# A change to a kernel

A Trainium2 kernel in raw Bass. Each change is traced through the code before it is run; then its result is given, and at the end why.

## The inputs

From the reference program:

~~~python
kernel_name = 'mk_rec_standalone_d1_rec_r8_7a23cd'
~~~

The reference program's inputs, by name, type and shape:

~~~text
r_dense_inputs: float32 [2048, 13]
r_sparse_inputs: int32 [2048, 26]
L0_rec_emb_tables: float32 [26, 12500, 64]
L0_rec_bot_W0: float32 [13, 512]
L0_rec_bot_b0: float32 [512]
L0_rec_bot_g0: float32 [512]
L0_rec_bot_beta0: float32 [512]
L0_rec_bot_W1: float32 [512, 256]
L0_rec_bot_b1: float32 [256]
L0_rec_bot_g1: float32 [256]
L0_rec_bot_beta1: float32 [256]
L0_rec_bot_W2: float32 [256, 64]
L0_rec_bot_b2: float32 [64]
L0_rec_bot_g2: float32 [64]
L0_rec_bot_beta2: float32 [64]
L0_rec_top_W0: float32 [415, 512]
L0_rec_top_b0: float32 [512]
L0_rec_top_g0: float32 [512]
L0_rec_top_beta0: float32 [512]
L0_rec_top_W1: float32 [512, 256]
L0_rec_top_b1: float32 [256]
L0_rec_top_g1: float32 [256]
L0_rec_top_beta1: float32 [256]
L0_rec_top_W2: float32 [256, 1]
L0_rec_top_b2: float32 [1]
L0_rec_top_g2: float32 [1]
L0_rec_top_beta2: float32 [1]
~~~

## The kernel

This version passes the check below. Parts that the changes do not touch are left out, as marked.

~~~python
from contextlib import ExitStack
import concourse.bass as bass
from concourse import mybir
F32 = mybir.dt.float32
F32R = mybir.dt.float32r
I32 = mybir.dt.int32
U32 = mybir.dt.uint32
ALU = mybir.AluOpType
ACT = mybir.ActivationFunctionType
P = 128
B = 2048
NF = 26
V = NF + 1
D = 64
VOCAB = 12500
DENSE = 13
H0, H1 = 512, 256
K0, K1 = H0 // P, H1 // P
EPS = 1e-5
QUAD = 32
NQ = P // QUAD
ZC = 7
UNIT = P // 2
PARTS = B // (2 * UNIT)
SLOTS = 3
LOOPS = (PARTS - 1) // SLOTS
LAST = PARTS - 1
LAST_SLOT = LAST % SLOTS
LAST_GROUPS = ((0, 8), (8, 12), (12, 13))
HALF = H0 // 2
TP = NF // 2
GROUP = 4
GROUPS = -(-TP // GROUP)
RX = UNIT // NQ
ZM = NF
CHUNK = 512
CHUNKS = B // CHUNK
CU = CHUNK // UNIT
PW = NF
FIRST_COLS = slice(0, SLOTS * PW)
LATER_COLS = slice(SLOTS * PW, PARTS * PW)
PARAMS = {}
# ... lines 43 to 47 left out
NPARAM = sum(w for _, w in PARAMS.values())
def group_pairs(g):
    return range(g * GROUP, min((g + 1) * GROUP, TP))
def quadrant_columns(q):
    return min(ZC, NF - ZC * q)
def rec_program(nc, idx, table, dense_t, params, identity, bw0, bw1, bw2, tw0x, twx, tw1, out):
    ctx = ExitStack()
    with ctx:
        def sb(name, shape, dt=F32):
            return ctx.enter_context(nc.sbuf_tensor(name, shape, dt))
        def ps(name, shape):
            return ctx.enter_context(nc.psum_tensor(name, shape, F32))
        def sem(name):
            return ctx.enter_context(nc.semaphore(name))
# ... lines 62 to 67 left out
        emb = sb("emb", [P, SLOTS, TP, 2, D])
        emb_last = emb[:, LAST_SLOT, :, :, :].rearrange("p k h d -> p (k h d)").rearrange(
            "p (h k d) -> p h k d", h=2, k=TP)
        TT = sb("TT", [P, 2, UNIT, V])
        Zs = sb("Zs", [P, ZC, 2 * UNIT])
        pre0 = sb("pre0", [P, 2, HALF])
        x_all = sb("x_all", [P, B])
        h0_block = sb("h0_block", [P, 2, CHUNK])
        h0_part = h0_block[:, 0, :].rearrange("p (k b) -> p k b", k=K0)
        hidden0 = {"hi": sb("hidden0_hi", [P, K0, B], F32R), "lo": sb("hidden0_lo", [P, K0, B], F32R)}
# ... lines 78 to 80 left out
        ident = sb("ident", [P, P])
        bw0_sb = sb("bw0_sb", [DENSE, H0])
        w1_sb = {"bot": sb("bw1_sb", [P, K0, H1]), "top": sb("tw1_sb", [P, K0, H1])}
        w1_scaled = {"hi": sb("w1_hi", [P, K0, H1], F32R), "lo": sb("w1_lo", [P, K0, H1], F32R)}
        bw2_sb = sb("bw2_sb", [P, K1, 2 * D])
        w2_scaled = sb("w2_scaled", [P, K1, 2 * D])
        tw0_sb = sb("tw0_sb", [P, ZC, H0])
        twx_sb = sb("twx_sb", [P, H0])
        stats = {("bot", 0): sb("stats_b0", [P, K0, CHUNKS, 6]), ("bot", 1): sb("stats_b1", [P, K1, CHUNKS, 6]),
                 ("bot", 2): sb("stats_b2", [P, 1, CHUNKS, 6]), ("top", 0): sb("stats_t0", [P, K0, PARTS, 6]),
                 ("top", 1): sb("stats_t1", [P, K1, CHUNKS, 6])}
# ... lines 92 to 103 left out
        logits = sb("logits", [P, CHUNK])
        logit_sum = sb("logit_sum", [P, 1])
        neg_mean = sb("neg_mean", [P, 1])
        logit_sq = sb("logit_sq", [P, CHUNK])
        sq_sum = sb("sq_sum", [P, 1])
        prob = sb("prob", [P, UNIT, CU])
        tr_bank = [ps("tr_bank%d" % k, [P, GROUP * P]) for k in range(2)]
        z_bank = [ps("z_bank%d" % k, [P, 512]) for k in range(2)]
        l0_bank = [ps("l0_bank%d" % k, [P, 512]) for k in range(K0)]
        last_tr_bank = [tr_bank[0], tr_bank[1], z_bank[1]]
        out_bank = [bank[:, :] for bank in l0_bank]
        small = tr_bank[1]
# ... lines 116 to 123 left out
        cleared = sem("cleared")
# ... lines 125 to 127 left out
        landed = [[sem("landed%d_%d" % (s, g)) for g in range(GROUPS)] for s in range(SLOTS)]
        landed_last = [[sem("landed_last%d_%d" % (h, g)) for g in range(len(LAST_GROUPS))] for h in range(2)]
        transposed = sem("transposed")
        tt_written = sem("tt_written")
        tt_x_written = sem("tt_x_written")
        z_started = sem("z_started")
        z_done = sem("z_done")
        z_taken_v = sem("z_taken_v")
        z_taken_a = sem("z_taken_a")
        l0_done = sem("l0_done")
        l0_relu = sem("l0_relu")
        top0_stats = sem("top0_stats")
        h0_hi = sem("h0_hi")
        h0_f32 = sem("h0_f32")
        h0_lo = {net: sem("h0_lo_" + net) for net in ("bot", "top")}
# ... lines 143 to 177 left out
        stored = sem("stored")
        def p_col(net, what, layer):
            at, width = PARAMS[net, what, layer]
            return par[:, at:at + width]
        def layer_width(net, layer):
            return PARAMS[net, "b", layer][1]
        def take_z(copy, bank, h, quadrants, x0=0, x1=RX):
            for j in quadrants:
                src = bank[QUAD * j:QUAD * j + V, x0 * ZM:x1 * ZM].rearrange("p (x c) -> p x c", c=ZM)
                for q in range(NQ):
                    w = quadrant_columns(q)
                    dst = Zs[QUAD * q:QUAD * q + V, 0:w, :].rearrange(
                        "p c (h x j) -> p h x j c", h=2, j=NQ)[:, h, x0:x1, j, :]
                    last = copy(dst, src[:, :, ZC * q:ZC * q + w])
            return last
        def last_blocks(g):
            k0, k1 = LAST_GROUPS[g]
            return [(k, min(k + 2, k1)) for k in range(k0, k1, 2)]
        def last_tt(copy, h, g, f):
            nb, n0 = len(last_blocks(g)), 2 * LAST_GROUPS[g][0]
            src = last_tr_bank[g][f * D:(f + 1) * D, 0:nb * P].rearrange("p (j e b) -> p j e b", j=nb, e=2)
            if g == len(LAST_GROUPS) - 1:
                return copy(TT[0:D, h, :, n0:n0 + 2].rearrange("p b e -> p e b"), src[:, 0, :, :])
            dst = TT[0:D, h, :, n0:n0 + 4 * nb].rearrange("p b (j n) -> p j n b", n=4)
            return copy(dst[:, :, 2 * f:2 * f + 2, :], src)
        def upper_copies(n):
            return n - n // len(LAST_GROUPS)
        def last_columns(h):
            return slice(LAST * 2 * UNIT + h * UNIT, LAST * 2 * UNIT + (h + 1) * UNIT)
        def act_copy(dst, src):
            return nc.scalar.activation(dst, src, ACT.Copy)
        block = ctx.enter_context(nc.Block())
        @block.sync
        def _(sp):
            sp.dma_start(idx_raw[:, FIRST_COLS], idx[:, FIRST_COLS]).then_inc(first_idx_loaded, 16)
            sp.dma_start(idx_raw[:, LATER_COLS], idx[:, LATER_COLS]).then_inc(idx_loaded, 16)
            sp.dma_start(dense_sb[:, :], dense_t).then_inc(bottom_loaded, 16)
            sp.dma_start(bw0_sb[:, :], bw0).then_inc(bottom_loaded, 16)
            sp.dma_start(par[:, :], params).then_inc(bottom_loaded, 16)
            sp.dma_start(w1_sb["bot"][:, :, :], bw1.rearrange("(k p) n -> p k n", p=P)).then_inc(bw1_loaded, 16)
            for dup in range(2):
                sp.dma_start(bw2_sb[:, :, dup * D:(dup + 1) * D],
                             bw2.rearrange("(k p) n -> p k n", p=P)).then_inc(bw1_loaded, 16)
            sp.dma_start(ident[:, :], identity).then_inc(ident_loaded, 16)
            sp.dma_start(tw0_sb[:, :, :], tw0x).then_inc(top_loaded, 16)
            sp.dma_start(twx_sb[:, :], twx).then_inc(top_loaded, 16)
            sp.dma_start(w1_sb["top"][:, :, :], tw1.rearrange("(k p) n -> p k n", p=P)).then_inc(top_loaded, 16)
            sp.wait_ge(prob_ready, 1)
            sp.dma_start(out, prob[0:P:QUAD, :, :].rearrange("p a b -> p (a b)")).then_inc(stored, 16)
            sp.wait_ge(stored, 16)
        @block.gpsimd
        def _(pool):
            for e in range(2):
                pool.iota(table_base[e * UNIT:(e + 1) * UNIT, :], pattern=[[2 * VOCAB, TP], [0, 2]],
                          base=e * VOCAB, channel_multiplier=0).then_inc(base_ready, 1)
            with pool.Fori(0, LOOPS) as it:
                for s in range(SLOTS):
                    pool.wait_ge(slot_open, it * SLOTS + (s + 1))
                    pool.sem_inc(part_started, 1)
                    for k in range(TP):
                        for h in range(2):
                            col = 2 * k + h
                            pool.indirect_dma_start(
                                out=emb[:, s, k, h, :], out_offset=None, in_=table,
                                in_offset=bass.IndirectOffsetOnAxis(ap=stage[:, s, col:col + 1], axis=0),
                            ).then_inc(landed[s][k // GROUP], 16)
            pool.wait_ge(slot_open, PARTS)
            pool.sem_inc(part_started, 1)
            for h in range(2):
                for g, (k0, k1) in enumerate(LAST_GROUPS):
                    for k in range(k0, k1):
                        col = 2 * k + h
                        pool.indirect_dma_start(
                            out=emb_last[:, h, k, :], out_offset=None, in_=table,
                            in_offset=bass.IndirectOffsetOnAxis(ap=stage[:, LAST_SLOT, col:col + 1], axis=0),
                        ).then_inc(landed_last[h][g], 16)
            for n, o in enumerate((0, 2, 1, 3)):
                pool.wait_ge(last_hi, n + 1)
                part = slice(LAST * 2 * UNIT, B)
                pool.tensor_tensor(hidden0["lo"][:, o, part], h0_part[:, o, :], hidden0["hi"][:, o, part],
                                   ALU.subtract).then_inc(last_lo, 1)
        @block.tensor
        def _(pe):
            def keep_clock(n, bank):
                for _ in range(n):
                    nc.tensor.matmul(bank[:, :], idle_operand[:, 0:P], idle_operand[:, :], start=True, stop=True)
            def layer_out(net, layer, k):
                if k >= len(out_bank):
                    pe.wait_ge(relu_done[net, layer], k - len(out_bank) + 1)
                return out_bank[k % len(out_bank)]
            def fold_shift(net, weights, layer, width):
                pe.wait_ge(coef_ready[net, layer], 1)
                shift = norm[net, layer][:, 9, :]
                kn = layer_width(net, layer)
                for o in range(width):
                    for k in range(kn):
                        mm = nc.tensor.matmul(small[:, o:o + 1], weights[:, k, o * P:(o + 1) * P],
                                              shift[:, k:k + 1], start=(k == 0), stop=(k == kn - 1))
                mm.then_inc(fold_done[net, layer], 1)
# ... lines 277 to 294 left out
                                nc.tensor.matmul(bank, w1_scaled["hi"][:, k, o * P:(o + 1) * P],
                                                 hidden0[part][:, k, ch * CHUNK:(ch + 1) * CHUNK],
                                                 start=(n == 0 and part == "hi"), stop=False)
# ... lines 298 to 300 left out
                            mm = nc.tensor.matmul(bank, w1_scaled["lo"][:, k, o * P:(o + 1) * P],
                                                  hidden0["hi"][:, k, ch * CHUNK:(ch + 1) * CHUNK],
                                                  start=False, stop=(n == K0 - 1))
# ... lines 304 to 315 left out
            pe.wait_ge(scaled_v["bot", 1], 1)
            pe.wait_ge(relu_done["bot", 1], CHUNKS * K1)
            for ch in range(CHUNKS):
                bank = layer_out("bot", 2, ch)
                for k in range(K1):
                    mm = nc.tensor.matmul(bank, w2_scaled[:, k, :], hidden1[:, k, ch * CHUNK:(ch + 1) * CHUNK],
                                          start=(k == 0), stop=(k == K1 - 1))
                mm.then_inc(mm_done["bot", 2], 1)
            pe.wait_ge(bias_ready["bot", 1], 1)
            pe.wait_ge(ident_loaded, 16)
            pe.wait_ge(top_loaded, 48)
            pe.wait_ge(cleared, 1)
            with pe.Fori(0, LOOPS) as it:
                for s in range(SLOTS):
                    i = it * SLOTS + s
                    for g in range(GROUPS):
                        pairs = group_pairs(g)
                        pe.wait_ge(landed[s][g], (it + 1) * (len(pairs) * 2 * 16))
                        if g >= 2:
                            pe.wait_ge(tt_written, i * GROUPS + (g - 1))
                        for c, k in enumerate(pairs):
                            tr = nc.tensor.transpose(tr_bank[g % 2][:, c * P:(c + 1) * P],
                                                     emb[:, s, k, :, :].rearrange("p h d -> p (h d)"),
                                                     ident[:, :])
                        tr.then_inc(transposed, 1)
                    pe.wait_ge(tt_written, (i + 1) * GROUPS)
                    pe.wait_ge(tt_x_written, i + 1)
                    pe.sem_inc(z_started, 1)
                    for h in range(2):
                        bank = z_bank[h]
                        for x in range(RX):
                            for j in range(NQ):
                                one = TT[h * D:(h + 1) * D, 0, x * NQ + j, :]
                                mm = nc.tensor.matmul(bank[QUAD * j:QUAD * j + V, x * ZM:(x + 1) * ZM],
                                                      one, one[:, 1:V], start=True, stop=True)
                        mm.then_inc(z_done, 1)
                    keep_clock(7, tr_bank[0])
                    pe.wait_ge(z_taken_v, (i + 1) * 2)
                    pe.wait_ge(z_taken_a, (i + 1) * 2)
                    for o in range(K0):
                        acc = l0_bank[o][:, 0:2 * UNIT]
                        cols = slice(o * P, (o + 1) * P)
                        nc.tensor.matmul(acc, twx_sb[:, cols], x_all[:, bass.ds(i * (2 * UNIT), 2 * UNIT)],
                                         start=True, stop=False)
                        for c in range(ZC):
                            mm = nc.tensor.matmul(acc, tw0_sb[:, c, cols], Zs[:, c, :],
                                                  start=False, stop=(c == ZC - 1))
                        mm.then_inc(l0_done, 1)
            def last_transposes(h, g):
                pe.wait_ge(landed_last[h][g], (LAST_GROUPS[g][1] - LAST_GROUPS[g][0]) * 16)
                for c, (k, k_end) in enumerate(last_blocks(g)):
                    tr = nc.tensor.transpose(last_tr_bank[g][0:(k_end - k) * D, c * P:(c + 1) * P],
                                             emb_last[:, h, k:k_end, :].rearrange("p k d -> p (k d)"),
                                             ident[:, :])
                tr.then_inc(last_transposed, 1)
            def last_z(h):
                pe.wait_ge(last_tt_v, (h + 1) * len(LAST_GROUPS))
                pe.wait_ge(last_tt_a, upper_copies((h + 1) * len(LAST_GROUPS)))
                pe.wait_ge(tt_x_written, PARTS)
                for y in range(2):
                    for x in range(y * RX // 2, (y + 1) * RX // 2):
                        for j in range(NQ):
                            one = TT[0:D, h, x * NQ + j, :]
                            mm = nc.tensor.matmul(z_bank[y][QUAD * j:QUAD * j + V, x * ZM:(x + 1) * ZM],
                                                  one, one[:, 1:V], start=True, stop=True)
                    mm.then_inc(last_z_done, 1)
            def last_layer0(h, t, columns):
                for c in columns:
                    for f in range(2):
                        acc = l0_bank[t][f * UNIT:(f + 1) * UNIT, 0:P]
                        cols = slice(f * HALF + t * P, f * HALF + (t + 1) * P)
                        if c < 0:
                            mm = nc.tensor.matmul(acc, x_all[:, last_columns(h)], twx_sb[:, cols],
                                                  start=True, stop=False)
                        else:
                            mm = nc.tensor.matmul(acc, Zs[:, c, h * UNIT:(h + 1) * UNIT],
                                                  tw0_sb[:, c, cols], start=False, stop=(c == ZC - 1))
                return mm
            def last_back(h, t, copied, relu):
                pe.wait_ge(copied, h + 1)
                if h > 0:
                    pe.wait_ge(relu, h)
                nc.tensor.transpose(l0_bank[2 + t][:, 0:P], pre0[:, h, t * P:(t + 1) * P],
                                    ident[:, :]).then_inc(last_backs, 1)
            def last_layer0_with_back(h):
                pe.wait_ge(last_taken_v, (h + 1) * 2)
                pe.wait_ge(last_taken_a, (h + 1) * 2)
                last_layer0(h, 0, range(-1, ZC)).then_inc(last_l0, 1)
                last_layer0(h, 1, range(-1, 3))
                last_back(h, 0, pre0_a, last_relu_a)
                last_layer0(h, 1, range(3, ZC)).then_inc(last_l0, 1)
# ... lines 407 to 448 left out
        def _(act):
            def relu_blocks(net, layer, blocks, dest, bias):
                for n, (o, ch) in enumerate(blocks):
                    act.wait_ge(mm_done[net, layer], n + 1)
                    nc.scalar.activation(dest[:, o, ch * CHUNK:(ch + 1) * CHUNK], out_bank[n % len(out_bank)],
                                         ACT.Relu, bias=bias[:, o:o + 1]).then_inc(relu_done[net, layer], 1)
            def std(net, layer, var, ready, count):
                act.wait_ge(ready, count)
                nc.scalar.activation(norm[net, layer][:, 1, 0:layer_width(net, layer)], var, ACT.Sqrt,
                                     bias=eps_col[:, :]).then_inc(std_ready[net, layer], 1)
            def layer_std(net, layer):
                std(net, layer, moments[net, layer][:, 0:layer_width(net, layer), 1], bn_step[net, layer], 1)
            def layer1(net):
                layer_std(net, 0)
                act.wait_ge(scale_ready[net, 0], 1)
                for k in range(K0 // 2, K0):
                    nc.scalar.activation(w1_scaled["hi"][:, k, :], w1_sb[net][:, k, :], ACT.Copy,
                                         scale=norm[net, 0][:, 8, k:k + 1]).then_inc(scaled_a[net, 0], 1)
                act.wait_ge(bias_ready[net, 0], 1)
                relu_blocks(net, 1, [(o, ch) for ch in range(CHUNKS) for o in range(K1)], hidden1, bias1[net])
            act.wait_ge(bottom_loaded, 48)
            for n in range(CHUNKS * K0):
# ... lines 471 to 477 left out
                nc.scalar.activation(h0_block[:, n % 2, :], bank, ACT.Relu,
                                     bias=bias).then_inc(relu_done["bot", 0], 1)
            act.wait_ge(bw1_loaded, 48)
            layer1("bot")
            layer_std("bot", 1)
            act.wait_ge(bias_ready["bot", 1], 1)
            relu_blocks("bot", 2, [(0, ch) for ch in range(CHUNKS)], x_all[:, :].rearrange("p (a b) -> p a b", a=1),
                        bias2["bot"])
            layer_std("bot", 2)
            act.wait_ge(coef_ready["bot", 2], 1)
            nc.scalar.activation(x_all[:, :], x_all[:, :], ACT.Identity, scale=norm["bot", 2][:, 8, 0:1],
                                 bias=norm["bot", 2][:, 9, 0:1]).then_inc(x_ready, 1)
            act.wait_ge(x_ready, 1)
            act.wait_ge(cleared, 1)
            with act.Fori(0, LOOPS) as it:
                for s in range(SLOTS):
                    i = it * SLOTS + s
                    for h in range(2):
                        half = slice(h * D, (h + 1) * D)
                        last = nc.scalar.activation(TT[half, 0, :, NF:V].rearrange("p b v -> p (b v)"),
                                                    x_all[half, bass.ds(i * (2 * UNIT) + h * UNIT, UNIT)],
                                                    ACT.Copy)
                    last.then_inc(tt_x_written, 1)
                    for h in range(2):
                        act.wait_ge(z_done, i * 2 + (h + 1))
                        take_z(act_copy, z_bank[h], h, (2, 3)).then_inc(z_taken_a, 1)
                    for o in range(K0):
                        act.wait_ge(l0_done, i * K0 + (o + 1))
                        nc.scalar.activation(h0_part[:, o, :], l0_bank[o][:, 0:2 * UNIT], ACT.Relu,
                                             bias=p_col("top", "b", 0)[:, o:o + 1]).then_inc(h0_f32, 1)
                        nc.scalar.activation(hidden0["hi"][:, o, bass.ds(i * (2 * UNIT), 2 * UNIT)],
                                             l0_bank[o][:, 0:2 * UNIT], ACT.Relu,
                                             bias=p_col("top", "b", 0)[:, o:o + 1]).then_inc(l0_relu, 1)
            for h in range(2):
                last = nc.scalar.activation(TT[0:D, h, :, NF:V].rearrange("p b v -> p (b v)"),
                                            x_all[0:D, last_columns(h)], ACT.Copy)
            last.then_inc(tt_x_written, 1)
            def last_upper(h, g):
                act.wait_ge(last_transposed, h * len(LAST_GROUPS) + g + 1)
                last_tt(act_copy, h, g, 1).then_inc(last_tt_a, 1)
            for h in range(2):
                for g in range(h, len(LAST_GROUPS) - 1):
# ... lines 520 to 539 left out
            layer_std("top", 1)
            act.wait_ge(logits_done, 1)
            act.wait_ge(bias_ready["top", 1], 1)
            nc.scalar.activation(logits[:, :], out_bank[0], ACT.Relu, bias=bias2["top"][:, :],
                                 accum_out=logit_sum[:, :]).then_inc(logit_summed, 1)
            act.wait_ge(logit_summed, 1)
            act.wait_ge(mean_ready, 1)
            nc.scalar.activation(logit_sq[:, :], logits[:, :], ACT.Square, bias=neg_mean[:, :],
                                 accum_out=sq_sum[:, :]).then_inc(sq_summed, 1)
            std("top", 2, out_bank[2][:, 0:1], sqmean_done, 1)
            act.wait_ge(coef_ready["top", 2], 1)
            nc.scalar.activation(prob[:, :, :].rearrange("p b u -> p u b"),
                                 logits[:, :].rearrange("p (u b) -> p u b", u=CU), ACT.Sigmoid,
                                 scale=norm["top", 2][:, 8, 0:1],
                                 bias=norm["top", 2][:, 9, 0:1]).then_inc(prob_ready, 1)
        @block.vector
        def _(dve):
            def chain(semaphore, count):
                done = [count]
                def step(ins):
                    done[0] += 1
                    ins.then_inc(semaphore, 1)
                    dve.wait_ge(semaphore, done[0])
                return step
            def block_stats(net, layer, blocks, src):
                for n, (o, ch) in enumerate(blocks):
                    dve.wait_ge(relu_done[net, layer], n + 1)
                    last = nc.vector.bn_stats(stats[net, layer][:, o, ch, :],
                                              src[:, o, ch * CHUNK:(ch + 1) * CHUNK])
                last.then_inc(stats_done[net, layer], 1)
                dve.wait_ge(stats_done[net, layer], 1)
# ... lines 571 to 582 left out
            def aggregate(net, layer, blocks):
                for k in blocks:
                    last = nc.vector.bn_aggr(moments[net, layer][:, k, :],
                                             stats[net, layer][:, k, :, :].rearrange("p a b -> p (a b)"))
                return last
            def coefficients(net, layer, scale_weights=None, blocks=None):
                v = norm[net, layer]
                w = layer_width(net, layer)
                step = chain(bn_step[net, layer], 0)
                step(aggregate(net, layer, range(w) if blocks is None else blocks))
                mean, var = moments[net, layer][:, 0:w, 0], moments[net, layer][:, 0:w, 1]
                step(nc.vector.tensor_scalar_add(v[:, 0, 0:w], var, EPS))
                scale_of(net, layer, step)
                if scale_weights:
                    scale_weights()
                step(nc.vector.tensor_tensor(v[:, 7, 0:w], v[:, 8, 0:w], mean, ALU.mult))
                nc.vector.tensor_tensor(v[:, 9, 0:w], p_col(net, "beta", layer), v[:, 7, 0:w],
                                        ALU.subtract).then_inc(coef_ready[net, layer], 1)
            def layer1(net, blocks=None):
                def scale_w1():
                    for k in range(K0 // 2):
                        nc.vector.tensor_scalar_mul(w1_scaled["hi"][:, k, :], w1_sb[net][:, k, :],
                                                    norm[net, 0][:, 8, k:k + 1]).then_inc(scaled_v[net, 0], 1)
                    for k, hi, count in ((0, scaled_v, 1), (2, scaled_a, 1), (1, scaled_v, 2), (3, scaled_a, 2)):
                        dve.wait_ge(hi[net, 0], count)
                        nc.vector.scalar_tensor_tensor(
                            out=w1_scaled["lo"][:, k, :], in0=w1_sb[net][:, k, :], scalar=norm[net, 0][:, 8, k:k + 1],
                            in1=w1_scaled["hi"][:, k, :], op0=ALU.mult, op1=ALU.subtract).then_inc(w1_lo[net], 1)
# ... lines 611 to 623 left out
            def make_rows(step, cols):
                step(nc.vector.tensor_scalar(idx_neg[:, cols], idx_raw[:, cols], 0.0, float(VOCAB),
                                             ALU.is_lt, ALU.mult))
                step(nc.vector.tensor_tensor(idx_wrapped[:, cols], idx_raw[:, cols], idx_neg[:, cols], ALU.add))
                step(nc.vector.tensor_scalar(idx_clamped[:, cols], idx_wrapped[:, cols], 0.0, float(VOCAB - 1),
                                             ALU.max, ALU.min))
            def stage_part(s, cols):
                nc.vector.tensor_tensor(stage[:, s, :], idx_clamped[:, cols], table_base[:, :],
                                        ALU.add).then_inc(slot_open, 1)
# ... lines 633 to 637 left out
                stage_part(s, slice(s * PW, (s + 1) * PW))
            dve.wait_ge(idx_loaded, 16)
            make_rows(step, LATER_COLS)
            nc.vector.memset(Zs[:, :, :], 0.0).then_inc(cleared, 1)
            nc.vector.memset(idx_clamped[:, PARTS * PW:(PARTS + SLOTS) * PW], 0.0).then_inc(consts_ready, 1)
            nc.vector.memset(idle_operand[:, :], 0.0).then_inc(consts_ready, 1)
            nc.vector.memset(ones[:, :], 1.0).then_inc(consts_ready, 1)
            nc.vector.memset(eps_col[:, :], EPS).then_inc(consts_ready, 1)
            nc.vector.memset(mean_of[:, :], 1.0 / (QUAD * B)).then_inc(consts_ready, 1)
            dve.wait_ge(consts_ready, 5)
            dve.wait_ge(bottom_loaded, 48)
# ... lines 649 to 654 left out
                nc.vector.tensor_tensor(hidden0["lo"][:, o, cols], h0_block[:, n % 2, :],
                                        hidden0["hi"][:, o, cols], ALU.subtract).then_inc(h0_lo["bot"], 1)
# ... lines 657 to 660 left out
            for k in range(K1):
                last = nc.vector.tensor_scalar_mul(w2_scaled[:, k, :], bw2_sb[:, k, :], norm["bot", 1][:, 8, k:k + 1])
            last.then_inc(scaled_v["bot", 1], 1)
            dve.wait_ge(fold_done["bot", 1], 1)
            nc.vector.tensor_tensor(bias2["bot"][:, :], small[:, 0:1], p_col("bot", "b", 2),
                                    ALU.add).then_inc(bias_ready["bot", 1], 1)
            block_stats("bot", 2, [(0, ch) for ch in range(CHUNKS)], x_all[:, :].rearrange("p (a b) -> p a b", a=1))
            coefficients("bot", 2)
            dve.wait_ge(cleared, 1)
            with dve.Fori(0, LOOPS) as it:
                for s in range(SLOTS):
                    i = it * SLOTS + s
                    for g in range(GROUPS):
                        n0, w = 2 * group_pairs(g)[0], 2 * len(group_pairs(g))
                        dve.wait_ge(transposed, i * GROUPS + (g + 1))
                        nc.vector.tensor_copy(
                            TT[:, 0, :, n0:n0 + w].rearrange("p b n -> p n b"),
                            tr_bank[g % 2][:, 0:w * UNIT].rearrange("p (n b) -> p n b", n=w),
                        ).then_inc(tt_written, 1)
                    stage_part(s, bass.ds((i + SLOTS) * PW, PW))
                    for h in range(2):
                        dve.wait_ge(z_done, i * 2 + (h + 1))
                        take_z(nc.vector.tensor_copy, z_bank[h], h, (0, 1)).then_inc(z_taken_v, 1)
                    for o in range(K0):
                        dve.wait_ge(l0_relu, i * K0 + (o + 1))
                        nc.vector.bn_stats(stats["top", 0][:, o, bass.ds(i, 1), :].rearrange("p a b -> p (a b)"),
                                           h0_part[:, o, :]).then_inc(top0_stats, 1)
                        part = bass.ds(i * (2 * UNIT), 2 * UNIT)
                        nc.vector.tensor_tensor(hidden0["lo"][:, o, part], h0_part[:, o, :],
                                                hidden0["hi"][:, o, part], ALU.subtract).then_inc(h0_lo["top"], 1)
            def last_stats(o):
                nc.vector.bn_stats(stats["top", 0][:, o, LAST, :], h0_part[:, o, :]).then_inc(top0_stats, 1)
            def last_lower(h, g):
                dve.wait_ge(last_transposed, h * len(LAST_GROUPS) + g + 1)
                last_tt(nc.vector.tensor_copy, h, g, 0).then_inc(last_tt_v, 1)
            def last_take(h):
                for y in range(2):
                    dve.wait_ge(last_z_done, h * 2 + y + 1)
                    take_z(nc.vector.tensor_copy, z_bank[y], h, (0, 1), y * RX // 2,
                           (y + 1) * RX // 2).then_inc(last_taken_v, 1)
            def last_pre0(h):
                dve.wait_ge(last_l0, h * 2 + 2)
                nc.vector.tensor_copy(pre0[:, h, P:HALF], l0_bank[1][:, 0:P]).then_inc(pre0_v, 1)
            def last_relu(h):
                dve.wait_ge(last_backs, h * 2 + 2)
                for f in range(2):
                    o = 2 * f + 1
                    last = nc.vector.tensor_scalar(h0_part[:, o, h * UNIT:(h + 1) * UNIT],
                                                   l0_bank[3][:, f * UNIT:(f + 1) * UNIT],
                                                   p_col("top", "b", 0)[:, o:o + 1], 0.0, ALU.add, ALU.max)
                last.then_inc(last_relu_v, 1)
# ... lines 712 to 732 left out
            def scale_w2():
                for k in range(K1):
                    last = nc.vector.tensor_scalar(tw2_rep[:, k, :], ones[:, 0:QUAD],
                                                   p_col("top", "W", 2)[:, k:k + 1],
                                                   norm["top", 1][:, 8, k:k + 1], ALU.mult, ALU.mult)
                last.then_inc(scaled_v["top", 1], 1)
            coefficients("top", 1, scale_w2)
            dve.wait_ge(coef_ready["top", 1], 1)
            nc.vector.tensor_tensor(shift_w2[:, :], norm["top", 1][:, 9, 0:K1], p_col("top", "W", 2),
                                    ALU.mult).then_inc(scaled_v["top", 1], 1)
            dve.wait_ge(fold_done["top", 1], 1)
            nc.vector.tensor_tensor(bias2["top"][:, :], small[:, 8:9], p_col("top", "b", 2),
                                    ALU.add).then_inc(bias_ready["top", 1], 1)
# ... lines 746 to 750 left out
            nc.vector.tensor_scalar_add(v[:, 0, 0:1], out_bank[2][:, 0:1], EPS).then_inc(bn_step["top", 2], 1)
            scale_of("top", 2, chain(bn_step["top", 2], 1))
            nc.vector.tensor_scalar(v[:, 9, 0:1], neg_mean[:, :], v[:, 8, 0:1], p_col("top", "beta", 2),
                                    ALU.mult, ALU.add).then_inc(coef_ready["top", 2], 1)
def kernel(**inputs):
# ... lines 756 to 758 left out
    from concourse.bass_utils import run_bass_kernel_spmd as run
    def get(name):
        return np.ascontiguousarray(inputs[name])
    def columns(vec):
        return vec.reshape(-1, P).T
    dense_t = get("r_dense_inputs").reshape(CHUNKS, UNIT, CU, DENSE).transpose(3, 0, 2, 1).reshape(DENSE, B)
    idx = get("r_sparse_inputs").reshape(CHUNKS, UNIT, CU // 2, 2, TP, 2)
    idx = idx.transpose(5, 1, 0, 2, 4, 3).reshape(P, PARTS * PW)
    params = np.zeros((P, NPARAM), np.float32)
    for (net, what, layer), (at, width) in PARAMS.items():
        vec = get("L0_rec_%s_%s%d" % (net, what, layer)).reshape(-1)
        if vec.size < P:
            vec = np.tile(vec, P // vec.size)
# ... lines 772 to 789 left out
    args = [nc.dram_tensor(k, a.shape, mb.dt.from_np(a.dtype), kind="ExternalInput").ap() for k, a in arrays.items()]
    out = nc.dram_tensor("out", (CHUNKS, CHUNK), mb.dt.float32, kind="ExternalOutput").ap()
# ... lines 792 to 795 left out
~~~

## The check

Each version is built for the chip and then run in the instruction-level simulator with its race detector on. The run must end, and the outputs must be finite and agree with the reference within bounds. A version can fail by a data race, a semaphore race, a deadlock, NaN or inf, wrong values, a read of memory that it has not written, or a refusal by the build. The simulator fills memory that was never written with NaN and refuses most reads of bytes that still belong to an earlier tile. The race detector takes semaphore waits and drains, with what follows from them, as order. Queue order serves between TensorE's matmuls and transposes, except in the row-tile case below; on another engine it does not order a compute instruction's write after an earlier compute instruction's read, whatever the distance. It also counts as data races, when nothing orders them, two engines on one PSUM bank and 32-partition quadrant, reads included; two matmuls from different row tiles of one tiling mode into one bank and quadrant; and two Pool instructions in which different Q7 cores both read or both write the same 16 partitions, the cores being counted from each operand's start partition. A wait on an engine's compute instruction covers its earlier compute instructions. Most reads of SBUF or PSUM bytes last written under another tensor's name are refused, padding included.

## Change 1, to the kernel above

~~~diff
--- before.py
+++ after.py
@@ -33,6 +33,10 @@
 GROUPS = -(-TP // GROUP)
 RX = UNIT // NQ
 ZM = NF
+VP = QUAD
+ZB = 4
+SETS = 2
+XB = 2 * RX // SETS // ZB
 CHUNK = 512
 CHUNKS = B // CHUNK
 CU = CHUNK // UNIT
@@ -68,8 +72,8 @@
         emb = sb("emb", [P, SLOTS, TP, 2, D])
         emb_last = emb[:, LAST_SLOT, :, :, :].rearrange("p k h d -> p (k h d)").rearrange(
             "p (h k d) -> p h k d", h=2, k=TP)
-        TT = sb("TT", [P, 2, UNIT, V])
-        Zs = sb("Zs", [P, ZC, 2 * UNIT])
+        TT = sb("TT", [P, 2, UNIT, VP])
+        Zs = sb("Zs", [P, SLOTS, ZC, 2 * UNIT])
         pre0 = sb("pre0", [P, 2, HALF])
         x_all = sb("x_all", [P, B])
         h0_block = sb("h0_block", [P, 2, CHUNK])
@@ -106,10 +110,12 @@
         neg_mean = sb("neg_mean", [P, 1])
         logit_sq = sb("logit_sq", [P, CHUNK])
         sq_sum = sb("sq_sum", [P, 1])
-        prob = sb("prob", [P, UNIT, CU])
+        prob = sb("prob", [P, CHUNK])
         tr_bank = [ps("tr_bank%d" % k, [P, GROUP * P]) for k in range(2)]
-        z_bank = [ps("z_bank%d" % k, [P, 512]) for k in range(2)]
-        l0_bank = [ps("l0_bank%d" % k, [P, 512]) for k in range(K0)]
+        z_set = ps("z_set", [P, ZB * 512])
+        z_bank = [z_set[:, k * 512:(k + 1) * 512] for k in range(ZB)]
+        l0_pair = [ps("l0_pair%d" % k, [P, 512]) for k in range(2)]
+        l0_bank = [l0_pair[0], l0_pair[1], z_bank[2], z_bank[3]]
         last_tr_bank = [tr_bank[0], tr_bank[1], z_bank[1]]
         out_bank = [bank[:, :] for bank in l0_bank]
         small = tr_bank[1]
@@ -181,12 +187,25 @@
             return par[:, at:at + width]
         def layer_width(net, layer):
             return PARAMS[net, "b", layer][1]
+        def l0_block_of(o):
+            return l0_pair[o % 2][:, 0:2 * UNIT]
+        def take_set(copy, s, t, quadrants):
+            for j in quadrants:
+                src = z_set[QUAD * j:QUAD * j + V, :].rearrange("p (k w) -> p k w", k=ZB)[
+                    :, :, 0:XB * NQ * ZM].rearrange("p k (u m) -> p k u m", m=NQ * ZM)
+                for q in range(NQ):
+                    w = quadrant_columns(q)
+                    dst = Zs[QUAD * q:QUAD * q + V, s, 0:w, t * UNIT:(t + 1) * UNIT].rearrange(
+                        "p c (k u j) -> p k u j c", k=ZB, j=NQ)[:, :, :, j, :]
+                    at = j * ZM + ZC * q
+                    last = copy(dst, src[:, :, :, at:at + w])
+            return last
         def take_z(copy, bank, h, quadrants, x0=0, x1=RX):
             for j in quadrants:
                 src = bank[QUAD * j:QUAD * j + V, x0 * ZM:x1 * ZM].rearrange("p (x c) -> p x c", c=ZM)
                 for q in range(NQ):
                     w = quadrant_columns(q)
-                    dst = Zs[QUAD * q:QUAD * q + V, 0:w, :].rearrange(
+                    dst = Zs[QUAD * q:QUAD * q + V, LAST_SLOT, 0:w, :].rearrange(
                         "p c (h x j) -> p h x j c", h=2, j=NQ)[:, h, x0:x1, j, :]
                     last = copy(dst, src[:, :, ZC * q:ZC * q + w])
             return last
@@ -223,7 +242,7 @@
             sp.dma_start(twx_sb[:, :], twx).then_inc(top_loaded, 16)
             sp.dma_start(w1_sb["top"][:, :, :], tw1.rearrange("(k p) n -> p k n", p=P)).then_inc(top_loaded, 16)
             sp.wait_ge(prob_ready, 1)
-            sp.dma_start(out, prob[0:P:QUAD, :, :].rearrange("p a b -> p (a b)")).then_inc(stored, 16)
+            sp.dma_start(out, prob[0:P:QUAD, :]).then_inc(stored, 16)
             sp.wait_ge(stored, 16)
         @block.gpsimd
         def _(pool):
@@ -324,43 +343,67 @@
             pe.wait_ge(bias_ready["bot", 1], 1)
             pe.wait_ge(ident_loaded, 16)
             pe.wait_ge(top_loaded, 48)
-            pe.wait_ge(cleared, 1)
-            with pe.Fori(0, LOOPS) as it:
+            pe.wait_ge(cleared, 2)
+            def part_transposes(it, i, s):
+                for g in range(GROUPS):
+                    pairs = group_pairs(g)
+                    pe.wait_ge(landed[s][g], (it + 1) * (len(pairs) * 2 * 16))
+                    if g >= 2:
+                        pe.wait_ge(tt_written, i * GROUPS + (g - 1))
+                    for c, k in enumerate(pairs):
+                        tr = nc.tensor.transpose(tr_bank[g % 2][:, c * P:(c + 1) * P],
+                                                 emb[:, s, k, :, :].rearrange("p h d -> p (h d)"),
+                                                 ident[:, :])
+                    tr.then_inc(transposed, 1)
+            def part_set(t):
+                for n in range(RX // SETS):
+                    k, g = divmod(n, XB)
+                    x = t * RX // SETS + n
+                    for h in range(2):
+                        four = TT[h * D:(h + 1) * D, 0, x * NQ:(x + 1) * NQ, :]
+                        mm = nc.tensor.matmul(z_bank[h * ZB // 2 + k][:, g * NQ * ZM:(g + 1) * NQ * ZM],
+                                              four.rearrange("p b n -> p (b n)"),
+                                              four[:, :, 1:V], start=True, stop=True)
+                mm.then_inc(z_done, 1)
+            def part_layer0(i, s):
+                for o in range(K0):
+                    cols = slice(o * P, (o + 1) * P)
+                    if o >= 2:
+                        pe.wait_ge(l0_relu, i * K0 + (o - 1))
+                    nc.tensor.matmul(l0_block_of(o), twx_sb[:, cols], x_all[:, bass.ds(i * (2 * UNIT), 2 * UNIT)],
+                                     start=True, stop=False)
+                    for c in range(ZC):
+                        mm = nc.tensor.matmul(l0_block_of(o), tw0_sb[:, c, cols], Zs[:, s, c, :],
+                                              start=False, stop=(c == ZC - 1))
+                    mm.then_inc(l0_done, 1)
+            def part(it, s, first=False):
+                i = it * SLOTS + s
+                part_transposes(it, i, s)
+                pe.wait_ge(tt_written, (i + 1) * GROUPS)
+                pe.wait_ge(tt_x_written, i + 1)
+                if not first:
+                    pe.wait_ge(z_taken_v, i * SETS)
+                    pe.wait_ge(z_taken_a, i * SETS)
+                pe.sem_inc(z_started, 1)
+                part_set(0)
+                if not first:
+                    if not (isinstance(i, int) and i == 1):
+                        pe.wait_ge(l0_relu, i * K0 - K0)
+                        pe.sem_inc(z_started, 1)
+                    part_layer0(i - 1, (s - 1) % SLOTS)
+                pe.wait_ge(z_taken_v, i * SETS + 1)
+                pe.wait_ge(z_taken_a, i * SETS + 1)
+                pe.sem_inc(z_started, 1)
+                part_set(1)
+            for s in range(SLOTS):
+                part(0, s, first=(s == 0))
+            with pe.Fori(1, LOOPS) as it:
                 for s in range(SLOTS):
-                    i = it * SLOTS + s
-                    for g in range(GROUPS):
-                        pairs = group_pairs(g)
-                        pe.wait_ge(landed[s][g], (it + 1) * (len(pairs) * 2 * 16))
-                        if g >= 2:
-                            pe.wait_ge(tt_written, i * GROUPS + (g - 1))
-                        for c, k in enumerate(pairs):
-                            tr = nc.tensor.transpose(tr_bank[g % 2][:, c * P:(c + 1) * P],
-                                                     emb[:, s, k, :, :].rearrange("p h d -> p (h d)"),
-                                                     ident[:, :])
-                        tr.then_inc(transposed, 1)
-                    pe.wait_ge(tt_written, (i + 1) * GROUPS)
-                    pe.wait_ge(tt_x_written, i + 1)
-                    pe.sem_inc(z_started, 1)
-                    for h in range(2):
-                        bank = z_bank[h]
-                        for x in range(RX):
-                            for j in range(NQ):
-                                one = TT[h * D:(h + 1) * D, 0, x * NQ + j, :]
-                                mm = nc.tensor.matmul(bank[QUAD * j:QUAD * j + V, x * ZM:(x + 1) * ZM],
-                                                      one, one[:, 1:V], start=True, stop=True)
-                        mm.then_inc(z_done, 1)
-                    keep_clock(7, tr_bank[0])
-                    pe.wait_ge(z_taken_v, (i + 1) * 2)
-                    pe.wait_ge(z_taken_a, (i + 1) * 2)
-                    for o in range(K0):
-                        acc = l0_bank[o][:, 0:2 * UNIT]
-                        cols = slice(o * P, (o + 1) * P)
-                        nc.tensor.matmul(acc, twx_sb[:, cols], x_all[:, bass.ds(i * (2 * UNIT), 2 * UNIT)],
-                                         start=True, stop=False)
-                        for c in range(ZC):
-                            mm = nc.tensor.matmul(acc, tw0_sb[:, c, cols], Zs[:, c, :],
-                                                  start=False, stop=(c == ZC - 1))
-                        mm.then_inc(l0_done, 1)
+                    part(it, s)
+            pe.wait_ge(z_taken_v, LAST * SETS)
+            pe.wait_ge(z_taken_a, LAST * SETS)
+            pe.wait_ge(l0_relu, (LAST - 1) * K0)
+            part_layer0(LAST - 1, (LAST - 1) % SLOTS)
             def last_transposes(h, g):
                 pe.wait_ge(landed_last[h][g], (LAST_GROUPS[g][1] - LAST_GROUPS[g][0]) * 16)
                 for c, (k, k_end) in enumerate(last_blocks(g)):
@@ -377,7 +420,7 @@
                         for j in range(NQ):
                             one = TT[0:D, h, x * NQ + j, :]
                             mm = nc.tensor.matmul(z_bank[y][QUAD * j:QUAD * j + V, x * ZM:(x + 1) * ZM],
-                                                  one, one[:, 1:V], start=True, stop=True)
+                                                  one[:, 0:V], one[:, 1:V], start=True, stop=True)
                     mm.then_inc(last_z_done, 1)
             def last_layer0(h, t, columns):
                 for c in columns:
@@ -388,7 +431,7 @@
                             mm = nc.tensor.matmul(acc, x_all[:, last_columns(h)], twx_sb[:, cols],
                                                   start=True, stop=False)
                         else:
-                            mm = nc.tensor.matmul(acc, Zs[:, c, h * UNIT:(h + 1) * UNIT],
+                            mm = nc.tensor.matmul(acc, Zs[:, LAST_SLOT, c, h * UNIT:(h + 1) * UNIT],
                                                   tw0_sb[:, c, cols], start=False, stop=(c == ZC - 1))
                 return mm
             def last_back(h, t, copied, relu):
@@ -488,26 +531,35 @@
             nc.scalar.activation(x_all[:, :], x_all[:, :], ACT.Identity, scale=norm["bot", 2][:, 8, 0:1],
                                  bias=norm["bot", 2][:, 9, 0:1]).then_inc(x_ready, 1)
             act.wait_ge(x_ready, 1)
-            act.wait_ge(cleared, 1)
-            with act.Fori(0, LOOPS) as it:
+            act.wait_ge(cleared, 2)
+            def part_relu(i):
+                for o in range(K0):
+                    act.wait_ge(l0_done, i * K0 + (o + 1))
+                    nc.scalar.activation(h0_part[:, o, :], l0_block_of(o), ACT.Relu,
+                                         bias=p_col("top", "b", 0)[:, o:o + 1]).then_inc(h0_f32, 1)
+                    nc.scalar.activation(hidden0["hi"][:, o, bass.ds(i * (2 * UNIT), 2 * UNIT)],
+                                         l0_block_of(o), ACT.Relu,
+                                         bias=p_col("top", "b", 0)[:, o:o + 1]).then_inc(l0_relu, 1)
+            def part(i, s, first=False):
+                for h in range(2):
+                    half = slice(h * D, (h + 1) * D)
+                    x_cols = x_all[half, bass.ds(i * (2 * UNIT), 2 * UNIT)].rearrange(
+                        "p (t h b) -> p t h b", t=SETS, h=2)[:, :, h, :]
+                    last = nc.scalar.activation(
+                        TT[half, 0, :, NF:V].rearrange("p (t b) v -> p t (b v)", t=SETS), x_cols, ACT.Copy)
+                last.then_inc(tt_x_written, 1)
+                act.wait_ge(z_done, i * SETS + 1)
+                take_set(act_copy, s, 0, (2, 3)).then_inc(z_taken_a, 1)
+                if not first:
+                    part_relu(i - 1)
+                act.wait_ge(z_done, i * SETS + 2)
+                take_set(act_copy, s, 1, (2, 3)).then_inc(z_taken_a, 1)
+            for s in range(SLOTS):
+                part(s, s, first=(s == 0))
+            with act.Fori(1, LOOPS) as it:
                 for s in range(SLOTS):
-                    i = it * SLOTS + s
-                    for h in range(2):
-                        half = slice(h * D, (h + 1) * D)
-                        last = nc.scalar.activation(TT[half, 0, :, NF:V].rearrange("p b v -> p (b v)"),
-                                                    x_all[half, bass.ds(i * (2 * UNIT) + h * UNIT, UNIT)],
-                                                    ACT.Copy)
-                    last.then_inc(tt_x_written, 1)
-                    for h in range(2):
-                        act.wait_ge(z_done, i * 2 + (h + 1))
-                        take_z(act_copy, z_bank[h], h, (2, 3)).then_inc(z_taken_a, 1)
-                    for o in range(K0):
-                        act.wait_ge(l0_done, i * K0 + (o + 1))
-                        nc.scalar.activation(h0_part[:, o, :], l0_bank[o][:, 0:2 * UNIT], ACT.Relu,
-                                             bias=p_col("top", "b", 0)[:, o:o + 1]).then_inc(h0_f32, 1)
-                        nc.scalar.activation(hidden0["hi"][:, o, bass.ds(i * (2 * UNIT), 2 * UNIT)],
-                                             l0_bank[o][:, 0:2 * UNIT], ACT.Relu,
-                                             bias=p_col("top", "b", 0)[:, o:o + 1]).then_inc(l0_relu, 1)
+                    part(it * SLOTS + s, s)
+            part_relu(LAST - 1)
             for h in range(2):
                 last = nc.scalar.activation(TT[0:D, h, :, NF:V].rearrange("p b v -> p (b v)"),
                                             x_all[0:D, last_columns(h)], ACT.Copy)
@@ -548,8 +600,7 @@
                                  accum_out=sq_sum[:, :]).then_inc(sq_summed, 1)
             std("top", 2, out_bank[2][:, 0:1], sqmean_done, 1)
             act.wait_ge(coef_ready["top", 2], 1)
-            nc.scalar.activation(prob[:, :, :].rearrange("p b u -> p u b"),
-                                 logits[:, :].rearrange("p (u b) -> p u b", u=CU), ACT.Sigmoid,
+            nc.scalar.activation(prob[:, :], logits[:, :], ACT.Sigmoid,
                                  scale=norm["top", 2][:, 8, 0:1],
                                  bias=norm["top", 2][:, 9, 0:1]).then_inc(prob_ready, 1)
         @block.vector
@@ -638,7 +689,8 @@
                 stage_part(s, slice(s * PW, (s + 1) * PW))
             dve.wait_ge(idx_loaded, 16)
             make_rows(step, LATER_COLS)
-            nc.vector.memset(Zs[:, :, :], 0.0).then_inc(cleared, 1)
+            nc.vector.memset(Zs[:, :, :, :], 0.0).then_inc(cleared, 1)
+            nc.vector.memset(TT[:, :, :, V:VP], 0.0).then_inc(cleared, 1)
             nc.vector.memset(idx_clamped[:, PARTS * PW:(PARTS + SLOTS) * PW], 0.0).then_inc(consts_ready, 1)
             nc.vector.memset(idle_operand[:, :], 0.0).then_inc(consts_ready, 1)
             nc.vector.memset(ones[:, :], 1.0).then_inc(consts_ready, 1)
@@ -666,28 +718,36 @@
                                     ALU.add).then_inc(bias_ready["bot", 1], 1)
             block_stats("bot", 2, [(0, ch) for ch in range(CHUNKS)], x_all[:, :].rearrange("p (a b) -> p a b", a=1))
             coefficients("bot", 2)
-            dve.wait_ge(cleared, 1)
-            with dve.Fori(0, LOOPS) as it:
+            dve.wait_ge(cleared, 2)
+            def part_stats(i):
+                for o in range(K0):
+                    dve.wait_ge(l0_relu, i * K0 + (o + 1))
+                    nc.vector.bn_stats(stats["top", 0][:, o, bass.ds(i, 1), :].rearrange("p a b -> p (a b)"),
+                                       h0_part[:, o, :]).then_inc(top0_stats, 1)
+                    cols = bass.ds(i * (2 * UNIT), 2 * UNIT)
+                    nc.vector.tensor_tensor(hidden0["lo"][:, o, cols], h0_part[:, o, :],
+                                            hidden0["hi"][:, o, cols], ALU.subtract).then_inc(h0_lo["top"], 1)
+            def part(i, s, first=False):
+                for g in range(GROUPS):
+                    n0, w = 2 * group_pairs(g)[0], 2 * len(group_pairs(g))
+                    dve.wait_ge(transposed, i * GROUPS + (g + 1))
+                    nc.vector.tensor_copy(
+                        TT[:, 0, :, n0:n0 + w].rearrange("p b n -> p n b"),
+                        tr_bank[g % 2][:, 0:w * UNIT].rearrange("p (n b) -> p n b", n=w),
+                    ).then_inc(tt_written, 1)
+                stage_part(s, bass.ds((i + SLOTS) * PW, PW))
+                dve.wait_ge(z_done, i * SETS + 1)
+                take_set(nc.vector.tensor_copy, s, 0, (0, 1)).then_inc(z_taken_v, 1)
+                if not first:
+                    part_stats(i - 1)
+                dve.wait_ge(z_done, i * SETS + 2)
+                take_set(nc.vector.tensor_copy, s, 1, (0, 1)).then_inc(z_taken_v, 1)
+            for s in range(SLOTS):
+                part(s, s, first=(s == 0))
+            with dve.Fori(1, LOOPS) as it:
                 for s in range(SLOTS):
-                    i = it * SLOTS + s
-                    for g in range(GROUPS):
-                        n0, w = 2 * group_pairs(g)[0], 2 * len(group_pairs(g))
-                        dve.wait_ge(transposed, i * GROUPS + (g + 1))
-                        nc.vector.tensor_copy(
-                            TT[:, 0, :, n0:n0 + w].rearrange("p b n -> p n b"),
-                            tr_bank[g % 2][:, 0:w * UNIT].rearrange("p (n b) -> p n b", n=w),
-                        ).then_inc(tt_written, 1)
-                    stage_part(s, bass.ds((i + SLOTS) * PW, PW))
-                    for h in range(2):
-                        dve.wait_ge(z_done, i * 2 + (h + 1))
-                        take_z(nc.vector.tensor_copy, z_bank[h], h, (0, 1)).then_inc(z_taken_v, 1)
-                    for o in range(K0):
-                        dve.wait_ge(l0_relu, i * K0 + (o + 1))
-                        nc.vector.bn_stats(stats["top", 0][:, o, bass.ds(i, 1), :].rearrange("p a b -> p (a b)"),
-                                           h0_part[:, o, :]).then_inc(top0_stats, 1)
-                        part = bass.ds(i * (2 * UNIT), 2 * UNIT)
-                        nc.vector.tensor_tensor(hidden0["lo"][:, o, part], h0_part[:, o, :],
-                                                hidden0["hi"][:, o, part], ALU.subtract).then_inc(h0_lo["top"], 1)
+                    part(it * SLOTS + s, s)
+            part_stats(LAST - 1)
             def last_stats(o):
                 nc.vector.bn_stats(stats["top", 0][:, o, LAST, :], h0_part[:, o, :]).then_inc(top0_stats, 1)
             def last_lower(h, g):
@@ -761,9 +821,16 @@
         return np.ascontiguousarray(inputs[name])
     def columns(vec):
         return vec.reshape(-1, P).T
-    dense_t = get("r_dense_inputs").reshape(CHUNKS, UNIT, CU, DENSE).transpose(3, 0, 2, 1).reshape(DENSE, B)
-    idx = get("r_sparse_inputs").reshape(CHUNKS, UNIT, CU // 2, 2, TP, 2)
-    idx = idx.transpose(5, 1, 0, 2, 4, 3).reshape(P, PARTS * PW)
+    dense_t = get("r_dense_inputs").T
+    sparse = get("r_sparse_inputs").reshape(PARTS, 2 * UNIT, TP, 2)
+    idx = np.empty((2, UNIT, PARTS, TP, 2), np.int32)
+    for i in range(PARTS):
+        if i < LAST:
+            part = sparse[i].reshape(SETS, 2, UNIT // SETS, TP, 2).transpose(4, 0, 2, 3, 1)
+        else:
+            part = sparse[i].reshape(2, UNIT, TP, 2).transpose(3, 1, 2, 0)
+        idx[:, :, i] = part.reshape(2, UNIT, TP, 2)
+    idx = idx.reshape(P, PARTS * PW)
     params = np.zeros((P, NPARAM), np.float32)
     for (net, what, layer), (at, width) in PARAMS.items():
         vec = get("L0_rec_%s_%s%d" % (net, what, layer)).reshape(-1)
~~~

### Trace

1. Hunks in order.
- Constants: VP = 32, ZB = 4, SETS = 2, XB = 2·16 // 2 // 4 = 4.
- `TT` last dim goes from 27 to 32; `Zs` gains a slot dim, [128, 3, 7, 128].
- `prob` becomes [128, 512]; `z_set` takes four banks; `l0_pair` two; `l0_bank` = pair 0, pair 1, `z_bank[2]`, `z_bank[3]`.
- New `l0_block_of`, `take_set`; `take_z` writes slot LAST_SLOT = 0.
- The store reads `prob[0:P:QUAD, :]`.
- PE loop: `cleared` 2, peeled first trip, `part_set`, layer 0 delayed one part, `keep_clock(7, ...)` dropped, tail `part_layer0(14, 2)`.
- `last_z` slices `one[:, 0:V]`; `last_layer0` reads slot 0.
- ACT loop: `take_set` quadrants 2 and 3, `part_relu(i - 1)`, tail `part_relu(14)`.
- The sigmoid is unpermuted.
- DVE: memsets of `Zs` and `TT[:, :, :, V:VP]`; loop with `part_stats(i - 1)`; tail `part_stats(14)`.
- Host: new `dense_t` and `idx` layouts.

2. Space. PSUM: 2 `tr_bank` + 4 `z_set` + 2 `l0_pair` = 8 banks, as before. SBUF grows by 2·64·5·4 = 2560 B (`TT`) plus 2·7·128·4 = 7168 B (`Zs`) per partition; several buffers are left out, so no total can be formed.

3. Operands of `part_set`. n runs 0..7, k = 0 or 1, g = 0..3. The bank is h·2 + k, columns g·104 to g·104+104, at most 416 of 512. The stationary `four` is [64, 4·32 = 128], contiguous, so the output fills 128 partitions; the moving `four[:, :, 1:V]` is [64, 4, 26] = 104 columns. Columns 27..31 are written by the new memset, and PE waits `cleared` 2. Row tiles h = 0 and h = 1 go to banks 0-1 and 2-3, never the same bank. Each matmul has start and stop, so cleared bits lose no sum.

4. Values. Bank index kk = 2h + k, block u = g, sample j: `dst` column is t·64 + kk·16 + u·4 + j = t·64 + h·32 + (n·4 + j). The `TT` row is b = t·32 + n·4 + j. The host reshapes samples as (t, h, 32), matching, and `x_cols` uses "(t h b)" likewise. `src` reads the diagonal at `j * ZM + ZC * q`, written columns only. Layouts agree.

5. Does `z_set` reuse close? PE `part_set(0)` of part i waits `z_taken_v/a` ≥ 2i; `part_set(1)` waits ≥ 2i+1. Takes wait `z_done` ≥ 2i+1 and 2i+2. DVE reads quadrants 0, 1 and ACT 2, 3. Each `take_set` increments on its last copy, which covers the earlier ones. Closed by those four waits.

6. `TT` and `tr_bank`. DVE copies of part i+1 follow DVE's `wait_ge(z_done, 2i+2)`, so `part_set(1)` of part i has read `TT`. ACT's x-copy follows its own wait on the same count. Transposes g = 0, 1 of part i+1 follow PE's `tt_written` ≥ 4(i+1). These hold.

7. `l0_pair` reuse. `part_layer0(i-1)` o = 0, 1 follow `l0_relu` ≥ 4i−4, all relus of part i−2; i = 1 has no predecessor. o = 2 waits 4(i−1)+1, the second activation of o = 0; o = 3 waits +2. ACT's reads wait `l0_done`. No cycle: ACT reaches `part_relu(i-1)` after take 0, which needs only `part_set(0)`.

8. `Zs` slots. Part i writes slot i%3, last read by `part_layer0(i-3)`, issued on PE in part i−2 before `part_set(0)` of part i, whose `z_done` the takes wait on. Layer 0 of part i−1 reads slot (i−1)%3 after `z_taken` ≥ 2i. Both directions are ordered.

9. Is `h0_part` still protected from being overwritten? ACT writes `h0_part[:, o, :]` in `part_relu`; DVE reads it in `part_stats` by `bn_stats` and `tensor_tensor`. The write of part i must follow the read of part i−1.
- Old order: DVE stats(i−1), then take(i), `z_taken_v` ≥ 2(i+1), PE layer 0(i), `l0_done`, ACT relu(i). The removed block carried this chain.
- New order on DVE in part 1: take_set(1, t=0) → `z_taken_v` = 3, `part_stats(0)`, take_set(1, t=1) → `z_taken_v` = 4.
- ACT `part_relu(1)` runs in part 2 and waits `l0_done` ≥ 5. `part_layer0(1)` is issued in PE part 2, after `pe.wait_ge(z_taken_v, i * SETS)` = 4. Increment 4 comes from the DVE copy after `part_stats(0)`, and a wait on an engine's compute instruction covers its earlier compute instructions. Closed.
- Middle, PE part 8: wait 16 follows `part_stats(6)`; layer 0(7) then relu(7). Closed.
- Tail: `z_taken_v` ≥ 30 follows `part_stats(13)`; `part_layer0(14)`, relu(14). Closed.

10. Semaphore counts. `z_started` now gains extra increments; no printed line waits on it. `tt_x_written` reaches 15 in the loop and 16 at the tail, meeting `PARTS`. `l0_relu` ≥ 56 at the tail is all relus of part 13. `cleared` is waited only at 2, both increments.

11. The tail, where banks changed alias. Transposes of the last part into `last_tr_bank` = `tr_bank[0]`, `tr_bank[1]`, `z_bank[1]` follow `z_taken` ≥ 30, the last loop takes. `last_layer0` writes `l0_bank[0]` and `l0_bank[1]`, which ACT reads in `part_relu(14)`. `last_layer0_with_back` waits `last_taken_a`, from ACT copies after `part_relu(14)` in ACT's program; covered. `last_back` writes `z_bank[2]` and `z_bank[3]`, read last by takes covered at 30. Tail writes to `Zs` slot 0 conflict with layer 0(12), long covered; `part_layer0(14)` reads slot 2. ACT's tail x-copy into `TT[0:D, h]` follows its `z_done` ≥ 30 wait. Tail writes of `h0_part` by ACT after `part_stats(14)` chain through `last_taken_v`, as DVE issues `part_stats(14)` first. The PE, ACT and DVE tail orders (lines 407-448, 520-539, 712-732) are left out.

12. Entry to the loop. Bottom-layer outputs use `out_bank[2]`, `out_bank[3]` = `z_bank[2]`, `z_bank[3]`, read by ACT `relu_blocks("bot", 2)`. The first `part_set(0)` waits `tt_x_written` ≥ 1, from an ACT copy after those relus. `part_layer0(0)` into pairs 0, 1 is covered the same way. ACT's first `Zs` write follows `cleared` 2.

13. Same-engine neighbours. DVE memsets `TT` padding and later copies other columns after waiting `cleared` 2. DVE `stage_part` rewrites `stage[:, s]` after `transposed`, which follows `landed`; `emb` slot s is refilled only after `slot_open`, after the last `transposed` wait. `take_set` operands have three free dims after the partition dim; a 3-D moving operand on the matmul carries strides of 32 and 1. The Trainium skill does not say whether the builder limits these, and no printed line breaks a stated rule.

14. Weighing. No printed access is left unordered and no wait forms a cycle. The riskiest new access is ACT's rewrite of `h0_part` in the delayed `part_relu`, closed by `pe.wait_ge(z_taken_v, i * SETS)` ahead of `part_layer0`. Residual risk lies in the builder's handling of the new operand shapes and in the unseen tail. The forecast is a pass.

Verdict before the run: it passes the check (chance of passing: 66 in 100).

### Result

The version passed the check. It also gave the right result on a Trainium2 chip.

## Why change 1 passed

A near version failed with a data race:

~~~text
PsumBankConflict: PSUM bank conflict (core 0): Activation READ(l0_pair0) and the earlier PE WRITE(l0_pair0) both use PSUM bank 6, partitions 0-31, and nothing orders them: the earlier instruction is PE instruction #214 and engine Activation is only synchronized with PE instructions through #206.
Prior Instruction I-689 :  PE Matmult out=[dt.float32@l0_pair0_set+128:[[512, 128], [1, 128]]] in=[dt.float32@Zs_set+768:[[2688, 128], [1, 128]], dt.float32@tw0_sb_set+3200:[[3584, 128], [1, 128]]] start_tensor_calc=False stop_tensor_calc=True tile_size=(128, 128) tile_position=(0, 0)  update:S[l0_done]++1
[cut]
~~~

From that version to this one:

~~~diff
--- before.py
+++ after.py
@@ -189,5 +189,5 @@
             return PARAMS[net, "b", layer][1]
         def l0_block_of(o):
-            return l0_pair[o // 2][:, (o % 2) * P:(o % 2 + 1) * P]
+            return l0_pair[o % 2][:, 0:2 * UNIT]
         def take_set(copy, s, t, quadrants):
             for j in quadrants:
@@ -369,4 +369,6 @@
                 for o in range(K0):
                     cols = slice(o * P, (o + 1) * P)
+                    if o >= 2:
+                        pe.wait_ge(l0_relu, i * K0 + (o - 1))
                     nc.tensor.matmul(l0_block_of(o), twx_sb[:, cols], x_all[:, bass.ds(i * (2 * UNIT), 2 * UNIT)],
                                      start=True, stop=False)
~~~

The change cuts the layer-0 accumulators from four banks to the two of `l0_pair`, so TensorE writes and ScalarE reads of one bank are an easy place to break. The deciding rule comes from the message and from the Trainium skill, PSUM — Partial Sum Buffer, which agree: two engines on one bank and quadrant must be ordered, even at different columns.

The near version used `l0_pair[o // 2][:, (o % 2) * P:(o % 2 + 1) * P]`, putting o = 0 and o = 1 in one bank. I-689 writes `l0_pair0` at +128, reads `Zs` at +768 (c = 6) and `tw0_sb` at +3200 = 6·512 + 128: the last matmul of o = 1 in part 0. The conflicting read is ACT's relu of o = 0, which waits only `l0_done` ≥ 1. PE #206 is eight matmuls before #214, and a block has eight, so #206 ends o = 0; the relu of o = 1 would wait for #214 itself.

The passing version uses `l0_pair[o % 2][:, 0:2 * UNIT]`, so neighbouring blocks alternate banks. `pe.wait_ge(l0_relu, i * K0 + (o - 1))` holds o = 2 and o = 3 until the second relu of o − 2 has read that bank; `pe.wait_ge(l0_relu, i * K0 - K0)` guards reuse across parts. The version without only the added wait is not run.

The trace in hindsight. Step 7 decided it: its `l0_relu` counts for o = 2, o = 3 and across parts are the waits that keep the bank ordered. Step 14 ranked the `h0_part` rewrite as riskiest, while the near version's run points at `l0_pair` bank sharing. Step 11 rested on left-out tail lines, assuming the order of ACT's and DVE's tail copies after `part_relu(14)` and `part_stats(14)`; step 10 spoke only for printed waits on `z_started`. The pass settles the doubts of step 2 on SBUF space, step 13 on the operand shapes of `take_set` and `part_set`, and step 14 on the tail; the chip run gave the right result as well.

To carry over. When matmul accumulators are packed into fewer PSUM banks, map each block to its bank and check that the reader of one block is ordered against the next matmul into that bank and quadrant, whatever the columns. Where the next matmul into a bank and quadrant is to follow the read, a TensorE wait must cover the reader's last instruction there.
